# A change to a kernel

A Trainium2 kernel in raw Bass. Each change is traced through the code before it is run; then its result is given, and at the end why.

## The inputs

From the reference program:

~~~python
kernel_name = 'mk_recurrent_d1_jaxref_r4_cfdb0b'
_drawn_inputs = setup_inputs
def setup_inputs(seed: int=0):
    np.random.seed(seed)
    _w = jnp.asarray
    def _L0_attn_setup():
        import jax, jax.numpy as jnp
        import numpy as np
        B, T, D, H = (4, 512, 256, 16)
        HD = D // H
        def l2_norm(x, eps=1e-12):
            return x / jnp.maximum(jnp.linalg.norm(x, axis=-1, keepdims=True), eps)
        key = jax.random.key(seed)
        ks = jax.random.split(key, 11)
        std = 0.02
        w = lambda k, shape: jax.random.normal(k, shape, jnp.float32) * std
        return dict(x=jax.random.normal(ks[0], (B, T, D), jnp.float32), Wq=w(ks[1], (D, D)), Wk=w(ks[2], (D, D)), Wv=w(ks[3], (D, D)), Wgamma=w(ks[4], (D, H)), Wf1=w(ks[5], (D, HD)), Wf2=w(ks[6], (HD, D)), Wog1=w(ks[7], (D, HD)), Wog2=w(ks[8], (HD, D)), norm_w=jnp.ones((D,), jnp.float32), Wo=w(ks[9], (D, D)))
    _L0_attn_in = _L0_attn_setup()
    def _L0_ffn_setup():
        import jax, jax.numpy as jnp
        import numpy as np
        B, S, D = (2, 512, 256)
        E, K, DFF = (8, 2, 4 * 256)
        EPS_GATE = 1e-08
        EPS_LN = 1e-05
        key = jax.random.key(seed)
        ks = jax.random.split(key, 4)
        scaled = lambda k, shape, fan: jax.random.normal(k, shape, jnp.float32) / np.sqrt(fan).astype(np.float32)
        return {'x': jax.random.normal(ks[0], (B, S, D), jnp.float32), 'Wg': scaled(ks[1], (D, E), D), 'bg': jnp.zeros((E,), jnp.float32), 'W1': scaled(ks[2], (E, D, DFF), D), 'b1': jnp.zeros((E, DFF), jnp.float32), 'W2': scaled(ks[3], (E, DFF, D), DFF), 'b2': jnp.zeros((E, D), jnp.float32), 'gamma': jnp.ones((D,), jnp.float32), 'beta': jnp.zeros((D,), jnp.float32)}
    _L0_ffn_in = _L0_ffn_setup()
    _d = {'L0_attn_x': _L0_attn_in['x'], 'L0_attn_Wq': _L0_attn_in['Wq'], 'L0_attn_Wk': _L0_attn_in['Wk'], 'L0_attn_Wv': _L0_attn_in['Wv'], 'L0_attn_Wgamma': _L0_attn_in['Wgamma'], 'L0_attn_Wf1': _L0_attn_in['Wf1'], 'L0_attn_Wf2': _L0_attn_in['Wf2'], 'L0_attn_Wog1': _L0_attn_in['Wog1'], 'L0_attn_Wog2': _L0_attn_in['Wog2'], 'L0_attn_norm_w': _L0_attn_in['norm_w'], 'L0_attn_Wo': _L0_attn_in['Wo'], 'L0_ffn_Wg': _L0_ffn_in['Wg'], 'L0_ffn_bg': _L0_ffn_in['bg'], 'L0_ffn_W1': _L0_ffn_in['W1'], 'L0_ffn_b1': _L0_ffn_in['b1'], 'L0_ffn_W2': _L0_ffn_in['W2'], 'L0_ffn_b2': _L0_ffn_in['b2'], 'L0_ffn_gamma': _L0_ffn_in['gamma'], 'L0_ffn_beta': _L0_ffn_in['beta']}
    _x0 = _d['L0_attn_x']
    _d['L0_attn_x'] = jax.random.normal(jax.random.fold_in(jax.random.key(seed), 1), (8, 512, 256), dtype=_x0.dtype)
    del _x0
    return _d
def setup_inputs(seed=0):
    import zlib
    import numpy as np
    out = dict(_drawn_inputs(seed))
    spreads = {'L0_attn_norm_w': (1.0, 0.2),
     'L0_ffn_bg': (0.0, 0.1),
     'L0_ffn_b1': (0.0, 0.365),
     'L0_ffn_b2': (0.0, 0.1),
     'L0_ffn_gamma': (1.0, 0.2),
     'L0_ffn_beta': (0.0, 0.404)}
    factors = {'L0_attn_Wgamma': 8.0,
     'L0_attn_Wf1': 8.0,
     'L0_attn_Wf2': 8.0,
     'L0_attn_Wog1': 8.0,
     'L0_attn_Wog2': 8.0}
    for name, (base, spread) in spreads.items():
        noise = np.random.default_rng([zlib.crc32(name.encode()), seed]).standard_normal(out[name].shape)
        drawn = base * np.exp(spread * noise) if base else spread * noise
        out[name] = jnp.asarray(drawn.astype(out[name].dtype))
    for name, factor in factors.items():
        out[name] = (out[name] * factor).astype(out[name].dtype)
    return out
~~~

## The kernel

This version passes the check below. Parts that the changes do not touch are left out, as marked.

~~~python
from contextlib import ExitStack
import concourse.bass as bass
from concourse import mybir
F32 = mybir.dt.float32
ALU = mybir.AluOpType
ACT = mybir.ActivationFunctionType
AX = mybir.AxisListType
P = 128
B, T, D = 8, 512, 256
H, HD = 16, 16
E, DFF = 8, 1024
KC = D // P
# ... lines 13 to 20 stand in the diff
RING = 16
NP = RING // 2
NCH = T // RING
# ... lines 24 to 29 left out
RS = 4
OB = 6
SL = 4
FR = 16
XW = D + 2
HEAD = 4
WOVEN = NCH - 4
LAG = 5
STATS = ((0, 4), (4, 8), (8, 16), (16, 24), (24, 32))
NORMS = tuple((q, q + 4) for q in range(0, NT - 4, 4)) + ((NT - 4, NT - 1), (NT - 1, NT))
GM = 4
# ... lines 41 to 48 stand in the diff
    ctx = ExitStack()
    with ctx:
        def sb(name, shape):
            return ctx.enter_context(nc.sbuf_tensor(name, shape, F32))
        def ps(name, shape):
            return ctx.enter_context(nc.psum_tensor(name, shape, F32))
        def sem(name):
            return ctx.enter_context(nc.semaphore(name))
# ... lines 57 to 63 stand in the diff
        tri = sb("tri", [P, P])
        ones = sb("ones", [P, P])
        zero = sb("zero", [ZP, ZR * XW])
        w_kq = sb("w_kq", [P, KC, 2 * D])
        w_vgg = sb("w_vgg", [P, KC, D + H + E])
# ... lines 69 to 73 left out
        w1_sb = [wts[:, 2 * n * KC * DFF:(2 * n + 1) * KC * DFF].rearrange("p (c n) -> p c n", c=KC) for n in range(2)]
        w2_sb = [wts[:, (2 * n + 1) * KC * DFF:(2 * n + 2) * KC * DFF].rearrange("p (m n) -> p m n", m=FC)
# ... lines 76 to 82 stand in the diff
        nmean = sb("nmean", [P, NT])
        var = sb("var", [P, NT])
# ... lines 85 to 88 left out
        logits = sb("logits", [P, NT, E])
        gw = sb("gw", [P, 5, NT, E])
        gs = sb("gs", [P, 6, NT])
        down8 = sb("down8", [P, E])
        xTs = [sb(f"xTs{n}", [P, KC, P]) for n in range(2)]
        t1 = [sb(f"t1_{n}", [2 * HD, P]) for n in range(2)]
        work = sb("work", [P, 32 * D])
        rec = work[:, 0:RS * H * REC].rearrange("p (u h c) -> p u h c", u=RS, h=H)
# ... lines 97 to 104 stand in the diff
        gam = sb("gam", [P, 2, H])
        hT = work[:, 0:FC * MT].rearrange("p (m t) -> p m t", m=FC)
        o2 = FC * MT
        xg = [work[:, o2 + n * MH * XW:o2 + (n + 1) * MH * XW].rearrange("p (s d) -> p s d", s=MH) for n in range(2)]
        o3 = o2 + 2 * MH * XW
        ysb = [work[:, o3 + n * MH * D:o3 + (n + 1) * MH * D].rearrange("p (s d) -> p s d", s=MH) for n in range(2)]
# ... lines 111 to 119 left out
        etab = ctx.enter_context(nc.sbuf_tensor("etab", [P, NM], mybir.dt.int32))
# ... lines 121 to 131 left out
        yab = wts[:, 0:o4].rearrange("p (r c g d) -> p r c g d", r=YR, c=2, g=GM)
        yn = wts[:, o4:o4 + 2 * GM * D].rearrange("p (u d) -> p u d", u=2 * GM)
        rbh = sb("rbh", [P, RB, RING, REC])
# ... lines 135 to 142 left out
        obh = sb("obh", [P, OB, RING, HD])
        psA = [ps(f"psA{n}", [P, 512]) for n in range(2)]
        psB = [ps(f"psB{n}", [P, 512]) for n in range(2)]
        psF = [ps(f"psF{n}", [P, 512]) for n in range(2)]
        psT = [ps(f"psT{n}", [P, 512]) for n in range(2)]
        sums = [psF[0], psF[1]]
        home_a = psT[1][:, 0:RING * HD].rearrange("p (t k) -> p t k", t=RING)
        home_u = psB[1][:, 0:4 * HD].rearrange("p (r j v) -> p r j v", r=2, j=2)
# ... lines 151 to 160 stand in the diff
        s_pool0 = sem("s_pool0")
        s_id = sem("s_id")
# ... lines 163 to 174 left out
        s_Fp = sem("s_Fp")
        s_sg = sem("s_sg")
# ... lines 177 to 183 stand in the diff
        s_ss = sem("s_ss")
        s_ssm = sem("s_ssm")
        s_fg = sem("s_fg")
        s_ng = sem("s_ng")
        s_kn = sem("s_kn")
# ... lines 189 to 195 stand in the diff
        s_sel = sem("s_sel")
        s_cnt = sem("s_cnt")
        s_slot = sem("s_slot")
        s_zero = sem("s_zero")
        s_gate1 = sem("s_gate1")
# ... lines 201 to 206 stand in the diff
        s_xg = [sem(f"s_xg{n}") for n in range(2)]
        s_xgT = sem("s_xgT")
# ... lines 209 to 212 left out
        s_y = sem("s_y")
# ... lines 214 to 221 left out
        s_yl = [sem(f"s_yl{n}") for n in range(YR)]
# ... lines 223 to 227 left out
        s_rb = [sem(f"s_rb{n}") for n in range(RB)]
        s_pp = sem("s_pp")
        s_prep = sem("s_prep")
        s_chain = sem("s_chain")
        s_dec = sem("s_dec")
# ... lines 233 to 241 stand in the diff
        s_fp = sem("s_fp")
        s_fr = sem("s_fr")
# ... lines 244 to 248 left out
        s_xl = [sem(f"s_xl{n}") for n in range(SL)]
        s_res = sem("s_res")
        s_out = [sem(f"s_out{n}") for n in range(SL)]
        x_v = x.rearrange("b (n t) d -> n b t d", t=RING)
        out_v = out.rearrange("b (n t) d -> n b t d", t=RING)
# ... lines 254 to 257 left out
        xs_z = xs_d.rearrange("(n p r) d -> n p (r d)", p=ZP, r=ZR)
        xs_v = xs_d.rearrange("(t s p) d -> t p s d", s=MH, p=P)
# ... lines 260 to 266 stand in the diff
                step(n, n, True, False)
            with eng.Fori(1, NT // s - 1) as turn:
# ... lines 269 to 271 left out
                step(n, n % s, False, True)
        def prepared(c):
# ... lines 274 to 279 stand in the diff
            n, u = g % NP, g // NP % RB
            eng.tensor_tensor(decayed[:, :, :], state[:, g % SR, :, :], over_v(rbh[:, u, 2 * n, F_:F_ + HD]),
                              ALU.mult).then_inc(s_dec, 1)
        def read_left(eng, g):
            n, u = (g - 1) % NP, (g - 1) // NP % RB
            eng.tensor_tensor(prod_q[:, g % SR, 0, :, 0:HD], state[:, g % SR, :, :],
                              over_v(rbh[:, u, 2 * n + 1, Q_:Q_ + HD]), ALU.mult).then_inc(s_q, 1)
        def read_found(eng, g):
            n, u = g % NP, g // NP % RB
            eng.tensor_tensor(prod_q[:, g % SR, 1, :, 0:HD], state[:, g % SR, :, :],
                              over_v(rbh[:, u, 2 * n, Q_:Q_ + HD]), ALU.mult).then_inc(s_q, 1)
# ... lines 291 to 297 left out
        def _(sp):
            def load_x(g):
                for n in range(*STATS[g]):
                    sp.dma_start(x_acc[:, n, 0:D], x_v[n]).then_inc(s_x[g], 16)
            load_x(0)
            for n, w in enumerate((wf1, wog1)):
                sp.dma_start(w_low[:, :, n * HD:(n + 1) * HD], w.rearrange("(c p) n -> p c n", p=P)).then_inc(s_w, 16)
            for n, w in enumerate((wk, wq)):
                sp.dma_start(w_kq[:, :, n * D:(n + 1) * D], w.rearrange("(c p) n -> p c n", p=P)).then_inc(s_w, 16)
            for w, lo, hi in ((wv, 0, D), (wgamma, D, D + H), (wg, D + H, D + H + E)):
                sp.dma_start(w_vgg[:, :, lo:hi], w.rearrange("(c p) n -> p c n", p=P)).then_inc(s_w, 16)
            sp.wait_ge(s_pool0, 1)
            for n, w in enumerate((wf2, wog2)):
                sp.dma_start(w_up[n * HD:(n + 1) * HD, n * D:(n + 1) * D], w).then_inc(s_w, 16)
            sp.dma_start(bg_bc[:, :], bg.partition_broadcast(P)).then_inc(s_w, 16)
            for g in range(1, len(STATS)):
                load_x(g)
            sp.dma_start(wo_sb[:, :, :], wo.rearrange("(c p) n -> p c n", p=P)).then_inc(s_c, 16)
# ... lines 316 to 330 stand in the diff
                sp.dma_start(rec_w[n], rec[:, u4, :, :].rearrange("p h c -> p (h c)")).then_inc(s_recd[u4], 16)
# ... lines 332 to 340 stand in the diff
                spill(n)
                if n < RB:
                    sp.wait_ge(s_recd[n % RS], 16)
# ... lines 344 to 350 stand in the diff
                store_chunk(c)
            for c in range(3, WOVEN - 1):
                next_chunk(c)
# ... lines 354 to 369 stand in the diff
                sp.dma_start(fx[:, n % SL, :], x_v[n]).then_inc(s_xl[n % SL], 16)
            def store(n):
                sp.wait_ge(s_res, n + 1)
                sp.dma_start(out_v[n], fx[:, n % SL, :]).then_inc(s_out[n % SL], 16)
            for n in range(2):
                fetch(n)
            for s in range((NCH - WOVEN) * NP):
                if s + 2 < NT - 1:
                    fetch(s + 2)
                if s >= LAG + 1:
# ... lines 380 to 392 stand in the diff
                store(n)
                if n + 3 < NT:
                    fetch_x(n + 3)
            for u in range(SL):
                sp.wait_ge(s_out[u], 16 * (NT // SL))
        @block.gpsimd
        def _(pool):
            pool.memset(w_up[:, :], 0.0).then_inc(s_pool0, 1)
            pool.memset(zero[:, :], 0.0).then_inc(s_pool0, 1)
            pool.iota(x_acc[:, :, D + 1], [[P, NT]], base=0, channel_multiplier=1,
                      allow_small_or_imprecise_dtypes=True).then_inc(s_pool0, 1)
# ... lines 404 to 409 stand in the diff
            pool.memset(neghalf[:, :], -0.5).then_inc(s_id, 1)
            for row, first, step in ((down8, E, -1), (thr, 0, MT), (tidx, 0, 1)):
# ... lines 412 to 414 left out
            pool.affine_select(out=ident[:, :], in_=ident[:, :], compare_op=ALU.not_equal, fill=1.0,
# ... lines 416 to 424 left out
            def factors(n, u, first, last):
                pool.wait_ge(s_f2, n + 1)
                pool.wait_ge(s_gam, n + 1)
                pool.tensor_tensor(f2[:, u, :].rearrange("p (h c) -> p h c", h=H), f2[:, u, :].rearrange("p (h c) -> p h c", h=H),
                                   gam[:, u, :].unsqueeze(2).broadcast_to([P, H, HD]), ALU.mult).then_inc(s_fg, 1)
# ... lines 430 to 434 left out
                pool.tensor_tensor(rinv[:, u, :], ssm[:, u, :], neghalf[:, 0:H], ALU.pow).then_inc(s_ng, 1)
# ... lines 436 to 445 left out
            pool.wait_ge(s_gate1, 1)
            pool.tensor_copy(idx[:, :], slot[:, :, :].rearrange("p t c -> p (t c)")).then_inc(s_idx, 1)
            pool.wait_ge(s_idx, 1)
            def scatter(n, c):
                pool.indirect_dma_start(xs_d, bass.IndirectOffsetOnAxis(idx[:, 2 * n + c:2 * n + c + 1], 0),
                                        x_acc[:, n, :], None).then_inc(s_sc, 16)
# ... lines 452 to 454 left out
            pool.tensor_copy(x_acc[:, :, D], gs[:, 4, :]).then_inc(s_idx, 1)
            pool.tensor_scalar(x_acc[:, :, D + 1], x_acc[:, :, D + 1], float(NT * P), None, ALU.add).then_inc(s_idx, 1)
# ... lines 457 to 476 left out
            def spreads(j):
                lo, hi = 2 * j, 2 * j + 2
                pool.wait_ge(s_sq, hi)
                pool.tensor_scalar(ysq[:, lo:hi], ysq[:, lo:hi], 1.0 / D, EPS, ALU.mult, ALU.add).then_inc(s_yp, 1)
# ... lines 481 to 485 left out
            def products(g):
# ... lines 487 to 490 left out
                if n == 0 and c > SHARED:
                    pool.wait_ge(s_pp, 3 * (c - SHARED))
                decay(pool, g)
                pool.wait_ge(s_o, 2 * (g - SR) + 1)
# ... lines 495 to 505 left out
            def sum_up(n):
                pool.wait_ge(s_xl[n % SL], 16 * (n // SL + 1))
                pool.wait_ge(s_sgm, n + 1)
                pool.tensor_tensor(fx[:, n % SL, :], fx[:, n % SL, :], f_sg[:, n % SL, :], ALU.add).then_inc(s_res, 1)
            def prepare_part(c, part):
                u, done = c % RB, 3 * (c - SHARED - 1)
                rows = rbh[:, u, :, :].rearrange("p (n j) c -> p n (j c)", j=2)
# ... lines 513 to 520 stand in the diff
                if part == 1:
                    pool.wait_ge(s_pp, done + 1)
                    pool.tensor_tensor(qa, qa, both(F_), ALU.mult).then_inc(s_pp, 1)
                if part == 2:
                    pool.wait_ge(s_pp, done + 2)
                    pool.tensor_tensor(fk, fk, both(REC + F_), ALU.mult).then_inc(s_pp, 1)
            number(0)
            landed = 0
            for g in range(SHARED * NP, T // 2):
                products(g)
                ready = LAND0 + landed // MH * LAND_STEP
                if landed < NM * MH and (g - SHARED * NP) * PAIR_STEP + LAND0 >= ready or g >= WOVEN * NP - 1:
                    while landed < NM * MH:
                        t, q = divmod(landed, MH)
                        land(t, q)
                        if q == 0 and t + 1 < NM:
                            number(t + 1)
# ... lines 538 to 545 stand in the diff
                        if s == hi - 1 and s < NT - 1:
                            out_scales(q)
# ... lines 548 to 551 left out
            for n in range((NCH - WOVEN) * NP - LAG - 1, NT):
# ... lines 553 to 556 left out
        def _(act):
            def normal(n):
                act.wait_ge(s_rstd, n + 1)
                act.activation(x_acc[:, n, 0:D], x_acc[:, n, 0:D], ACT.Identity, bias=shift[:, bass.ds(n, 1)],
                               scale=rstd[:, bass.ds(n, 1)]).then_inc(s_xn, 1)
# ... lines 562 to 568 left out
            def heads(row):
                return row.rearrange("p (h c) -> p h c", h=H)
            def silus(n, u4, first, last):
# ... lines 572 to 578 left out
                act.activation(t1[u][:, :], psT[u][0:2 * HD, D:D + P], ACT.Copy).then_inc(s_t1, 1)
# ... lines 580 to 584 left out
                act.activation(sg[:, u, :], psA[u][:, :], ACT.Sigmoid).then_inc(s_sg, 1)
                act.wait_ge(s_Bp, n + 1)
# ... lines 587 to 599 stand in the diff
                if not (first and u == 0):
                    act.wait_ge(s_ss, n)
                act.activation(heads(ksq), rec[:, u4, :, K_:K_ + HD], ACT.Square).then_inc(s_ksq, 1)
# ... lines 603 to 605 left out
            per_tile(act, silus, RS)
            act.wait_ge(s_gt, 1)
            act.activation(gw[:, 0, :, :], gw[:, 0, :, :], ACT.Exp).then_inc(s_exp, 1)
            act.wait_ge(s_b1t, 1)
            act.activation(b1_sb[:, :], psT[0][:, 0:E * FC], ACT.Copy).then_inc(s_b1, 1)
            act.wait_ge(s_c, 16 * N_C)
# ... lines 612 to 623 stand in the diff
                act.dma_start(w1_sb[v][:, :, :], w1_v[e]).then_inc(s_w1d[v], 16)
            def load_w2(e, v):
                act.dma_start(w2_sb[v][:, :, :], w2_v[e]).then_inc(s_w2d[v], 16)
            def load_rows(t, v):
                act.dma_start(xg[v][:, :, :], xs_v[t]).then_inc(s_xg[v], 16)
            def turn_rows(t, v):
                act.wait_ge(s_xgT, t + 1)
                act.activation(xgT[:, :, :], psT[0][:, :].rearrange("p (c t) -> p c t", c=KC), ACT.Copy).then_inc(s_xgs, 1)
            def expert_tile(t, v, first, last):
                e = act.value_load(etab[0:1, bass.ds(t, 1)], min_val=0, max_val=E - 1)
                for m in range(FC):
                    act.wait_ge(s_h, t * (FC // 2) + (m // 2 + 1))
                    act.activation(hT[:, m, :], psA[m // 2 % 2][:, m % 2 * MT:(m % 2 + 1) * MT], ACT.Gelu,
                                   bias=b1_sb[:, bass.ds(e * FC + m, 1)]).then_inc(s_hb, 1)
# ... lines 638 to 642 left out
                for q in range(MH):
                    act.wait_ge(s_y, t * MH + (q + 1))
                    if not first:
                        act.wait_ge(s_yd[v], (t // 2) * (16 * MH))
                    act.activation(ysb[v][:, q, :], psF[q][:, 0:D], ACT.Copy, scale=xg[v][:, q, D:D + 1]).then_inc(s_ys, 1)
# ... lines 648 to 670 left out
            def load_y(g):
                for c in range(2):
                    act.dma_start(yab[:, g % YR, c, :, :], y_v[c, g]).then_inc(s_yl[g % YR], 16)
            def summed(n):
                return sums[n // 2 % 2][:, n % 2 * D:(n % 2 + 1) * D]
            def moments(j):
                lo, hi = 2 * j, 2 * j + 2
                act.wait_ge(s_yab, j + 1)
                for n in range(lo, hi):
                    if j > 0:
                        act.wait_ge(s_sq, n - 1)
                    act.activation(junk[:, n % 2, :], summed(n), ACT.Copy, accum_out=ysum[:, n:n + 1]).then_inc(s_sum, 1)
# ... lines 683 to 736 left out
        def _(pe):
            def turn(n, u, first):
# ... lines 739 to 741 left out
                for c in range(KC):
                    mm = pe.transpose(psT[u][:, c * P:(c + 1) * P], x_acc[:, n, c * P:(c + 1) * P], ident[:, :])
                mm.then_inc(s_T, 1)
            def project(n, u, first, last):
# ... lines 746 to 748 left out
                for c in range(KC):
                    mm = pe.matmul(psT[u][0:2 * HD, D:D + P], w_low[:, c, :], xTs[u][:, c, :],
                                   start=(c == 0), stop=(c == KC - 1))
                mm.then_inc(s_L, 1)
                if not first:
                    pe.wait_ge(s_kq, n - 1)
                for c in range(KC):
                    mm = pe.matmul(psA[u][:, :], xTs[u][:, c, :], w_kq[:, c, :], start=(c == 0), stop=(c == KC - 1))
                mm.then_inc(s_A, 1)
# ... lines 758 to 760 left out
                for c in range(KC):
                    mm = pe.matmul(psB[u][:, 0:D + H + E], xTs[u][:, c, :], w_vgg[:, c, :],
                                   start=(c == 0), stop=(c == KC - 1))
# ... lines 764 to 770 stand in the diff
            pe.wait_ge(s_w, 16 * N_W)
            for n in range(NT):
                project(n, n % 2, n < 2, n == NT - 1)
            pe.wait_ge(s_c, 16 * N_C)
            pe.transpose(psT[0][:, 0:E * FC], b1_rows[:, :], ident[0:E * FC, 0:E * FC]).then_inc(s_b1t, 1)
            pe.wait_ge(s_kq, NT)
            pe.wait_ge(s_lg, NT)
            pe.wait_ge(s_sel, 1)
# ... lines 779 to 785 stand in the diff
                    for q in range(MH):
                        mm = pe.transpose(psT[0][:, c * MT + q * P:c * MT + (q + 1) * P],
                                          xg[v][:, q, c * P:(c + 1) * P], ident[:, :])
                mm.then_inc(s_xgT, 1)
            def expert_tile(t, v, nth, last):
# ... lines 791 to 793 left out
                for m in range(FC):
                    if m % 2 == 0:
                        pe.wait_ge(s_hb, t * FC + (m + 2))
                    for c in range(KC):
                        mm = pe.matmul(psA[m // 2 % 2][:, m % 2 * MT:(m % 2 + 1) * MT], w1_sb[v][:, c, m * P:(m + 1) * P],
                                       xgT[:, c, :], start=(c == 0), stop=(c == KC - 1))
                    if m % 2 == 1:
# ... lines 801 to 816 stand in the diff
                    expert_tile(tp * 2 + v, v, tp, False)
            expert_tile(NM - 1, 0, (NM - 1) // 2, True)
            def add_experts(j):
                g = j // 2
                pe.wait_ge(s_yl[g % YR], 32 * (g // YR + 1))
# ... lines 822 to 830 stand in the diff
                if j > 1:
# ... lines 832 to 834 left out
                for c in range(KC):
                    for n in range(2 * j, 2 * j + 2):
                        mm = pe.transpose(psT[0][:, (2 * c + n % 2) * P:(2 * c + n % 2 + 1) * P],
                                          yn[:, n % (2 * GM), c * P:(c + 1) * P], ident[:, :])
                mm.then_inc(s_yT, 1)
            def turn_back(j):
# ... lines 841 to 843 left out
                for n in range(2):
                    for c in range(KC):
                        mm = pe.transpose(psB[0][:, n * D + c * P:n * D + (c + 1) * P], gT[:, j % 2, c, n * P:(n + 1) * P],
                                          ident[:, :])
                mm.then_inc(s_gB, 1)
            def out_rows(n):
# ... lines 850 to 853 left out
                for c in range(KC):
                    mm = pe.transpose(psT[0][:, c * P:(c + 1) * P], f_on[:, n % FR, c * P:(c + 1) * P], ident[:, :])
                mm.then_inc(s_oT, 1)
# ... lines 857 to 859 left out
                for c in range(KC):
                    mm = pe.matmul(psA[v][:, 0:D], oTs[v][:, c, :], wo_sb[:, c, :], start=(c == 0), stop=(c == KC - 1))
                mm.then_inc(s_s, 1)
# ... lines 863 to 874 left out
        def _(dve):
            def spread(lo, hi, count, at):
# ... lines 877 to 880 left out
                dve.tensor_tensor(lt[:, 0, 0:n], me, mo, ALU.add).then_inc(count, 1)
                dve.tensor_tensor(lt[:, 2, 0:n], ve, vo, ALU.add).then_inc(count, 1)
                dve.wait_ge(count, at + 1)
                dve.scalar_tensor_tensor(out=lt[:, 1, 0:n], in0=lt[:, 1, 0:n], scalar=D / 4.0, in1=lt[:, 1, 0:n],
                                         op0=ALU.mult, op1=ALU.mult).then_inc(count, 1)
                dve.wait_ge(count, at + 2)
                dve.tensor_scalar(nmean[:, lo:hi], lt[:, 0, 0:n], -0.5, None, ALU.mult).then_inc(count, 1)
                dve.wait_ge(count, at + 4)
                dve.tensor_tensor(lt[:, 2, 0:n], lt[:, 2, 0:n], lt[:, 1, 0:n], ALU.add).then_inc(count, 1)
                dve.wait_ge(count, at + 6)
# ... lines 891 to 898 left out
            def heads(row):
                return row.rearrange("p (h c) -> p h c", h=H)
            def sides(row):
                return row.rearrange("p (s h c) -> p h s c", s=2, h=H)
            def silu(n):
                u, u4 = n % 2, n % RS
                dve.wait_ge(s_sg, n + 1)
                if n >= RS:
                    dve.wait_ge(s_recd[u4], (n // RS) * 16)
                dve.tensor_tensor(rec[:, u4, :, K_:K_ + 2 * HD].rearrange("p h (s c) -> p h s c", s=2), sides(psA[u][:, :]),
                                  sides(sg[:, u, :]), ALU.mult).then_inc(s_kq, 1)
            def square_sums(n):
                u = n % 2
                dve.wait_ge(s_v, n + 1)
                dve.tensor_tensor(logits[:, n, :], psB[u][:, D + H:D + H + E], bg_bc[:, :], ALU.add).then_inc(s_lg, 1)
# ... lines 914 to 916 left out
                dve.tensor_reduce(ss[:, u, :], heads(ksq), AX.X, ALU.add).then_inc(s_ss, 1)
            def scale_k(n):
                u, u4 = n % 2, n % RS
                dve.wait_ge(s_ng, n + 1)
                dve.tensor_tensor(rec[:, u4, :, K_:K_ + HD], rec[:, u4, :, K_:K_ + HD],
                                  rinv[:, u, :].unsqueeze(2).broadcast_to([P, H, HD]), ALU.mult).then_inc(s_kn, 1)
            def scale_a(n):
                u, u4 = n % 2, n % RS
                dve.wait_ge(s_kn, n + 1)
                dve.wait_ge(s_fg, n + 1)
                dve.scalar_tensor_tensor(out=rec[:, u4, :, A_:A_ + HD], in0=rec[:, u4, :, K_:K_ + HD], scalar=-1.0,
                                         in1=heads(f2[:, u, :]), op0=ALU.mult, op1=ALU.mult).then_inc(s_rec, 1)
            def route():
                wide = [P, NT, E]
                def over_e(v):
                    return gs[:, v, :].unsqueeze(2).broadcast_to(wide)
                rank = down8[:, :].unsqueeze(1).broadcast_to(wide)
                done = [0]
                def link(ins):
                    ins.then_inc(s_dG, 1)
                    done[0] += 1
                    dve.wait_ge(s_dG, done[0])
                ex, pr, m1, rest_, m2 = (gw[:, i, :, :] for i in range(5))
# ... lines 940 to 942 left out
                dve.tensor_tensor(ex, logits[:, :, :], over_e(0), ALU.subtract).then_inc(s_gt, 1)
# ... lines 944 to 947 left out
                def largest(values, top, at, mask):
# ... lines 949 to 952 left out
                    link(dve.tensor_tensor(mask, rank, over_e(at), ALU.is_equal))
                largest(pr, 2, 3, m1)
                link(dve.scalar_tensor_tensor(out=rest_.rearrange("p t e -> p (t e)"), in0=m1.rearrange("p t e -> p (t e)"),
                                              scalar=-2.0, in1=pr.rearrange("p t e -> p (t e)"), op0=ALU.mult, op1=ALU.add))
                largest(rest_, 4, 5, m2)
                dve.tensor_tensor(sel.rearrange("p (t e) -> p t e", e=E), m1, m2, ALU.add).then_inc(s_sel, 1)
                link(dve.tensor_tensor(gs[:, 0, :], gs[:, 2, :], gs[:, 4, :], ALU.add))
                link(dve.tensor_scalar(gs[:, 0, :], gs[:, 0, :], 1e-8, None, ALU.add))
# ... lines 961 to 967 stand in the diff
                    link(dve.tensor_tensor_scan(cum[:, :, e], ones[:, 0:NT], tot[:, :, e], 0.0, ALU.mult, ALU.add))
                link(dve.tensor_tensor(cmp16[:, :, :], cum[:, NT - 1, :].unsqueeze(2).broadcast_to([P, E, B * T // MT]),
                                       thr[:, :].unsqueeze(1).broadcast_to([P, E, B * T // MT]), ALU.is_gt))
                link(dve.tensor_reduce(nte[:, 0, :], cmp16[:, :, :], AX.X, ALU.add))
                link(dve.tensor_tensor_scan(nte[:, 1, :], ones[:, 0:E], nte[:, 0, :], 0.0, ALU.mult, ALU.add))
                link(dve.tensor_tensor(nte[:, 2, :], nte[:, 1, :], nte[:, 0, :], ALU.subtract))
                link(dve.tensor_scalar(nte[:, 2, :], nte[:, 2, :], float(MT), None, ALU.mult))
                link(dve.tensor_tensor(cum[:, :, :], cum[:, :, :], tot[:, :, :], ALU.subtract))
                link(dve.tensor_tensor(cum[:, :, :], cum[:, :, :], psT[0][:, 0:NT * E].rearrange("p (t e) -> p t e", e=E), ALU.add))
                link(dve.tensor_tensor(cum[:, :, :], cum[:, :, :], nte[:, 2, :].unsqueeze(1).broadcast_to(wide), ALU.add))
                for c, mask in enumerate((m1, m2)):
                    link(dve.tensor_tensor(mask, mask, cum[:, :, :], ALU.mult))
                    link(dve.tensor_reduce(slot[:, :, c], mask, AX.X, ALU.add))
                across = [P, NM, E - 1]
                link(dve.tensor_tensor(cmpt[:, :, :], tidx[:, :].unsqueeze(2).broadcast_to(across),
# ... lines 983 to 993 stand in the diff
                dve.wait_ge(s_fb, hi)
                spread(lo, hi, s_fs, 6 * q)
                dve.tensor_scalar(var[:, lo:hi], lt[:, 2, 0:hi - lo], 1.0 / D, EPS, ALU.mult, ALU.add).then_inc(s_fv, 1)
            def gated(n):
                dve.wait_ge(s_s, n + 1)
                dve.wait_ge(s_g2, n + 1)
                if n >= SL:
                    dve.wait_ge(s_res, n - SL + 1)
                dve.tensor_tensor(f_sg[:, n % SL, :], psA[n % 2][:, 0:D], x_acc[:, n, 0:D], ALU.mult).then_inc(s_sgm, 1)
            def prepare(c, u):
# ... lines 1004 to 1013 left out
                dve.tensor_tensor(home[:, :, 1, :] if c >= SHARED else a2, a2, f1, ALU.mult).then_inc(s_prep, 1)
                dve.tensor_tensor(q1, q1, f1, ALU.mult).then_inc(s_prep, 1)
                dve.tensor_tensor(k1, k1, f2_, ALU.mult).then_inc(s_prep, 1)
                dve.tensor_reduce(pair[:, :, :], cross[:, :, :, :], AX.X, ALU.add).then_inc(s_prep, 1)
# ... lines 1018 to 1022 left out
            def prepared_rows(c, u):
                dve.wait_ge(s_pp, 3 * (c - SHARED))
                dve.wait_ge(s_chain, c * NP * CHAIN)
                dve.tensor_copy(home_a, rbh[:, u, :, A_:A_ + HD]).then_inc(s_prep, 1)
                dve.tensor_copy(prod_a[:, :, :, :, HD].rearrange("p n j v -> p (n j) v"), rbh[:, u, :, V_:V_ + HD])\
                    .then_inc(s_prep, 1)
                dve.tensor_reduce(pair[:, :, :], cross[:, :, :, :], AX.X, ALU.add).then_inc(s_prep, 1)
# ... lines 1030 to 1032 left out
            def sum_row(g, side):
# ... lines 1034 to 1037 left out
                if row % RING == 0 and c >= OB:
                    dve.wait_ge(s_od[c % OB], c // OB * 16)
                dve.tensor_reduce(obh[:, c % OB, row % RING, :], prod_q[:, g % SR, side, :, :], AX.X, ALU.add).then_inc(s_o, 1)
            def two_steps(g, tile=None, out_tile=None):
                n, u, par = g % NP, g // NP % RB, g % 2
                homed = g // NP >= SHARED
# ... lines 1044 to 1047 left out
                out1 = home_o if homed else outer[:, 0, :, :]
                coef = home_a[:, 2 * n:2 * n + 2, :] if homed else rbh[:, u, 2 * n:2 * n + 2, A_:A_ + HD]
# ... lines 1050 to 1057 stand in the diff
                if not shared(g):
                    decay(dve, g)
                elif g > 2:
                    sum_row(g - 2, 0)
                dve.wait_ge(s_chain, done + 1)
                if homed:
                    for j, side in enumerate((u1, raw)):
                        dve.tensor_reduce(side, prod_a[:, n, j, :, :], AX.X, ALU.add).then_inc(s_chain, 1)
                else:
                    dve.tensor_reduce(ubuf[:, par, :, :], prod_a[:, n, :, :, :], AX.X, ALU.add).then_inc(s_chain, 2)
# ... lines 1068 to 1073 left out
                dve.wait_ge(s_chain, done + 3)
                dve.scalar_tensor_tensor(out=u2, in0=u1, scalar=pair[:, 1, n:n + 1], in1=raw, op0=ALU.mult, op1=ALU.add)\
                    .then_inc(s_chain, 1)
                dve.tensor_tensor(out1, over_v(rbh[:, u, 2 * n, K_:K_ + HD]), over_k(u1), ALU.mult).then_inc(s_chain, 1)
                dve.wait_ge(s_chain, done + 4)
# ... lines 1079 to 1084 left out
                dve.wait_ge(s_chain, done + 5)
                dve.wait_ge(s_dec, g + 1)
                dve.tensor_tensor(out1, decayed[:, :, :], out1, ALU.add).then_inc(s_chain, 1)
# ... lines 1088 to 1094 left out
                dve.wait_ge(s_chain, done + 7)
                dve.tensor_tensor(new, out1, outer[:, 1, :, :], ALU.add).then_inc(s_chain, 1)
# ... lines 1097 to 1103 left out
            def chunk(c, u, slots=None, outs=None):
                dve.wait_ge(s_rb[u], c // RB * 16 + 16)
                if c == SHARED:
                    dve.wait_ge(s_v, NT)
                    dve.wait_ge(s_gam, NT)
                if c <= SHARED:
                    prepare(c, u)
                else:
                    prepared_rows(c, u)
# ... lines 1113 to 1118 stand in the diff
            in_stats(1)
            dve.wait_ge(s_w, 16 * N_W)
            for n in range(HEAD):
# ... lines 1122 to 1132 left out
            for c in range(NCH):
                chunk(c, c % RB, HEAD + c * NP if c < 4 else None, (c - WOVEN) * NP if c >= WOVEN else None)
            dve.wait_ge(s_chain, T // 2 * CHAIN + 1)
            read_left(dve, T // 2)
            for g in (T // 2 - 2, T // 2 - 1):
# ... lines 1138 to 1146 stand in the diff
_INS = ['L0_attn_x', 'L0_attn_Wq', 'L0_attn_Wk', 'L0_attn_Wv', 'L0_attn_Wgamma', 'L0_attn_Wf1', 'L0_attn_Wf2',
        'L0_attn_Wog1', 'L0_attn_Wog2', 'L0_attn_norm_w', 'L0_attn_Wo', 'L0_ffn_Wg', 'L0_ffn_bg', 'L0_ffn_W1',
# ... lines 1149 to 1168 left out
~~~

## The check

Each version is built for the chip and then run in the instruction-level simulator with its race detector on. The run must end, and the outputs must be finite and agree with the reference within bounds. A version can fail by a data race, a semaphore race, a deadlock, NaN or inf, wrong values, a read of memory that it has not written, or a refusal by the build. The simulator fills memory that was never written with NaN and refuses most reads of bytes that still belong to an earlier tile.

## Change 1, to the kernel above

~~~diff
--- before.py
+++ after.py
@@ -13,8 +13,8 @@
 FC = DFF // P
 NT = B * T // P
 NTB = T // P
-REC = 5 * HD
-A_, F_, K_, Q_, V_ = (HD * n for n in range(5))
+REC = 6 * HD
+A_, F_, O_, K_, Q_, V_ = (HD * n for n in range(6))
 MT = 256
 MH = MT // P
 NM = (2 * B * T - E) // MT + E
@@ -41,8 +41,9 @@
 YR = 3
 SR = 4
 RB = 3
+GATED = 3
 SHARED = 7
-LAND0, LAND_STEP = 390.0, 16.46
+LAND0, LAND_STEP = 390.0, 14.8
 PAIR_STEP = 3.83
 def build(nc, x, wq, wk, wv, wgamma, wf1, wf2, wog1, wog2, norm_w, wo,
           wg, bg, w1, b1, w2, b2, gamma, beta, out):
@@ -57,7 +58,6 @@
         rec_d = nc.dram_tensor("rec_d", [NCH, RING, B, H, REC], F32, kind="Internal").ap()
         xs_d = nc.dram_tensor("xs_d", [NM * MT, XW], F32, kind="Internal").ap()
         y_d = nc.dram_tensor("y_d", [2 * NT * P + ZP * ZR, D], F32, kind="Internal").ap()
-        og_d = nc.dram_tensor("og_d", [NT, P, D], F32, kind="Internal").ap()
         o_d = nc.dram_tensor("o_d", [NCH, RING, B, D], F32, kind="Internal").ap()
         x_acc = sb("x_acc", [P, NT, XW])
         ident = sb("ident", [P, P])
@@ -76,7 +76,8 @@
                  for n in range(2)]
         b1_rows = sb("b1_rows", [E * FC, P])
         b1_sb = sb("b1_sb", [P, E * FC])
-        b2_sb = sb("b2_sb", [1, E, D])
+        b2_sb = sb("b2_sb", [4 * E, 4, D])
+        cwT = sb("cwT", [4 * E, NT // 4, P])
         bg_bc = sb("bg_bc", [P, E])
         gb = sb("gb", [P, 2, KC])
         stats = sb("stats", [P, NT, 6])
@@ -97,8 +98,7 @@
         o1 = RS * H * REC
         sg = work[:, o1:o1 + 4 * D].rearrange("p (u n) -> p u n", u=2)
         f2 = work[:, o1 + 4 * D:o1 + 6 * D].rearrange("p (u n) -> p u n", u=2)
-        ogs = work[:, o1 + 6 * D:o1 + 10 * D].rearrange("p (u n) -> p u n", u=RS)
-        ksq = work[:, o1 + 10 * D:o1 + 11 * D]
+        ksq = work[:, o1 + 6 * D:o1 + 7 * D]
         ss = sb("ss", [P, 2, H])
         ssm = sb("ssm", [P, 2, H])
         rinv = sb("rinv", [P, 2, H])
@@ -151,10 +151,9 @@
         home_o = psB[1][:, 4 * HD:4 * HD + HD * HD].rearrange("p (v k) -> p v k", v=HD)
         oTs = xTs
         sel = gw[:, 0, :, :].rearrange("p t e -> p (t e)")
-        b2_flat = b2_sb[:, :, :].rearrange("a e n -> a (e n)")
         f_on = work[:, 0:FR * D].rearrange("p (u d) -> p u d", u=FR)
-        fog, fx, f_sg = (work[:, (FR + n * SL) * D:(FR + (n + 1) * SL) * D].rearrange("p (u d) -> p u d", u=SL)
-                         for n in range(3))
+        fx, f_sg = (work[:, (FR + n * SL) * D:(FR + (n + 1) * SL) * D].rearrange("p (u d) -> p u d", u=SL)
+                    for n in range(2))
         s_x = [sem(f"s_x{n}") for n in range(len(STATS))]
         s_w = sem("s_w")
         s_c = sem("s_c")
@@ -177,7 +176,6 @@
         s_gam = sem("s_gam")
         s_v = sem("s_v")
         s_f = sem("s_f")
-        s_og = sem("s_og")
         s_f2 = sem("s_f2")
         s_kq = sem("s_kq")
         s_ksq = sem("s_ksq")
@@ -189,7 +187,6 @@
         s_lg = sem("s_lg")
         s_rec = sem("s_rec")
         s_recd = [sem(f"s_recd{n}") for n in range(RS)]
-        s_ogd = [sem(f"s_ogd{n}") for n in range(RS)]
         s_gt = sem("s_gt")
         s_exp = sem("s_exp")
         s_dG = sem("s_dG")
@@ -201,6 +198,9 @@
         s_idx = sem("s_idx")
         s_sc = sem("s_sc")
         s_b1t = sem("s_b1t")
+        s_cw = sem("s_cw")
+        s_cwT = sem("s_cwT")
+        s_cws = sem("s_cws")
         s_b1 = sem("s_b1")
         s_w1d = [sem(f"s_w1d{n}") for n in range(2)]
         s_w2d = [sem(f"s_w2d{n}") for n in range(2)]
@@ -233,9 +233,9 @@
         s_q = sem("s_q")
         s_pad = sem("s_pad")
         s_o = sem("s_o")
+        s_og = sem("s_og")
         s_od = [sem(f"s_od{n}") for n in range(OB)]
         s_fl = [sem(f"s_fl{n}") for n in range(SL)]
-        s_mul = sem("s_mul")
         s_fb = sem("s_fb")
         s_fs = sem("s_fs")
         s_fv = sem("s_fv")
@@ -260,7 +260,7 @@
         y_v = y_d[0:2 * NT * P, :].rearrange("(c g n p) d -> c g p n d", c=2, n=GM, p=P)
         w1_v = w1.rearrange("e (c p) n -> e p c n", p=P)
         w2_v = w2.rearrange("e (m p) n -> e p m n", p=P)
-        N_W, N_C = 10, 9
+        N_W, N_C = 10, 12
         block = ctx.enter_context(nc.Block())
         def per_tile(eng, step, s=2):
             for n in range(s):
@@ -274,6 +274,9 @@
             return 8 * min(c + 1, SHARED + 1) + (c >= SHARED) + 3 * max(0, c - SHARED)
         def shared(g):
             return g // NP >= SHARED
+        def gate_outputs(eng, c):
+            eng.tensor_tensor(obh[:, c % OB, :, :], obh[:, c % OB, :, :], rbh[:, c % RB, :, O_:O_ + HD], ALU.mult)\
+                .then_inc(s_og, 1)
         def over_v(row):
             return row.unsqueeze(1).broadcast_to([P, HD, HD])
         def decay(eng, g):
@@ -316,15 +319,14 @@
             for c in range(KC):
                 sp.dma_start(nw[:, c:c + 1], norm_w.rearrange("(p a) -> p a", a=1)[c * P:(c + 1) * P]).then_inc(s_c, 16)
             sp.dma_start(b1_rows[:, :], b1.rearrange("e (m p) -> (e m) p", p=P)).then_inc(s_c, 16)
-            sp.dma_start(b2_sb[:, :, :], b2.rearrange("(a e) n -> a e n", a=1)).then_inc(s_c, 16)
+            sp.wait_ge(s_pool0, 5)
+            for n in range(4):
+                sp.dma_start(b2_sb[n * E:(n + 1) * E, n, :], b2).then_inc(s_c, 16)
             for v, vec in enumerate((gamma, beta)):
                 for c in range(KC):
                     sp.dma_start(gb[:, v, c:c + 1], vec.rearrange("(p a) -> p a", a=1)[c * P:(c + 1) * P]).then_inc(s_c, 16)
-            sp.wait_ge(s_pool0, 4)
             def spill(n):
                 u4 = n % RS
-                sp.wait_ge(s_og, n + 1)
-                sp.dma_start(og_d[n], ogs[:, u4, :]).then_inc(s_ogd[u4], 16)
                 sp.wait_ge(s_rec, n + 1)
                 sp.wait_ge(s_f, n + 1)
                 sp.wait_ge(s_v, n + 1)
@@ -332,9 +334,10 @@
             def load_chunk(c, u):
                 sp.dma_start(rbh[:, u, :, :], rec_r[c]).then_inc(s_rb[u], 16)
             def store_chunk(c):
+                sp.wait_ge(s_og, c + 1)
                 sp.dma_start(o_w[c], obh[:, c % OB, :, :]).then_inc(s_od[c % OB], 16)
             def next_chunk(c):
-                sp.wait_ge(s_o, (c + 1) * RING)
+                sp.wait_ge(s_og, c + 1)
                 sp.wait_ge(s_recd[(c + RB) % RS], 16 * ((c + RB) // RS + 1))
                 load_chunk(c + RB, c % RB)
             for n in range(NT):
@@ -344,7 +347,7 @@
                     load_chunk(n, n)
                 if n < ZN:
                     sp.dma_start(xs_z[n], zero[:, :]).then_inc(s_zero, 16)
-                done, at = divmod(n - HEAD + 1, NP)
+                done, at = divmod(n - HEAD - GATED, NP)
                 if at == 0 and done > 0:
                     next_chunk(done - 1)
             for c in range(3):
@@ -354,16 +357,13 @@
                 store_chunk(c)
             for u in range(2):
                 sp.wait_ge(s_yd[u], 16 * MH * ((NM + 1 - u) // 2))
-            for u in range(RS):
-                sp.wait_ge(s_ogd[u], 16 * (NT // RS))
             def fetch(n):
                 sp.wait_ge(s_od[n % OB], 16 * (n // OB + 1))
                 if n >= FR:
                     sp.wait_ge(s_oT, n - FR + 1)
                 if n >= SL:
-                    sp.wait_ge(s_mul, n - SL + 1)
+                    sp.wait_ge(s_fb, n - SL + 1)
                 sp.dma_start(f_on[:, n % FR, :], o_r[n]).then_inc(s_fl[n % SL], 16)
-                sp.dma_start(fog[:, n % SL, :], og_d[n]).then_inc(s_fl[n % SL], 16)
             def fetch_x(n):
                 if n >= SL:
                     sp.wait_ge(s_out[n % SL], 16 * (n // SL))
@@ -380,13 +380,12 @@
                     store(s - LAG - 1)
                 if s + 2 >= LAG:
                     fetch_x(s + 2 - LAG)
-                if s % NP == 0:
+                if s % NP == GATED:
                     c = WOVEN + s // NP - 1
-                    sp.wait_ge(s_o, (c + 1) * RING)
+                    sp.wait_ge(s_og, c + 1)
                     if c + RB < NCH:
                         load_chunk(c + RB, c % RB)
                     store_chunk(c)
-            sp.wait_ge(s_o, NCH * RING)
             store_chunk(NCH - 1)
             fetch(NT - 1)
             for n in range((NCH - WOVEN) * NP - LAG - 1, NT):
@@ -404,6 +403,7 @@
             pool.wait_ge(s_pool0, 3)
             pool.iota(zero[:, :].rearrange("p (r d) -> p r d", r=ZR)[:, :, D + 1], [[1, ZR]], base=2 * NT * P,
                       channel_multiplier=ZR, allow_small_or_imprecise_dtypes=True).then_inc(s_pool0, 1)
+            pool.memset(b2_sb[:, :, :], 0.0).then_inc(s_pool0, 1)
             pool.memset(ident[:, :], 0.0).then_inc(s_id, 1)
             pool.memset(tri[:, :], 1.0).then_inc(s_id, 1)
             pool.memset(ones[:, :], 1.0).then_inc(s_id, 1)
@@ -513,8 +513,8 @@
                 wide = [P, NP, 2, HD]
                 def both(column):
                     return rows[:, :, column:column + HD].unsqueeze(2).broadcast_to(wide)
-                qa = rows[:, :, Q_:Q_ + 4 * HD].rearrange("p n (s w) -> p n s w", s=2)[:, :, :, 0:HD]
-                fk = rows[:, :, F_:F_ + 2 * HD].rearrange("p n (s w) -> p n s w", s=2)
+                qa = rows[:, :, Q_:2 * REC - Q_].rearrange("p n (s w) -> p n s w", s=2)[:, :, :, 0:HD]
+                fk = rows[:, :, F_:2 * K_ - F_].rearrange("p n (s w) -> p n s w", s=2)[:, :, :, 0:HD]
                 if part == 0:
                     pool.wait_ge(s_rb[u], c // RB * 16 + 16)
                     pool.tensor_tensor(cross.rearrange("p s n k -> p n s k"), qa, both(K_), ALU.mult).then_inc(s_pp, 1)
@@ -538,8 +538,11 @@
                         landed += 1
                         if g < WOVEN * NP - 1:
                             break
-                if 3 <= g % NP < 6 and g // NP + 1 < NCH:
-                    prepare_part(g // NP + 1, g % NP - 3)
+                if g % NP == GATED and g // NP > SHARED:
+                    pool.wait_ge(s_o, g // NP * RING)
+                    gate_outputs(pool, g // NP - 1)
+                if 4 <= g % NP < 7 and g // NP + 1 < NCH:
+                    prepare_part(g // NP + 1, g % NP - 4)
                 s = g - WOVEN * NP
                 if s >= 0:
                     for q, (lo, hi) in enumerate(NORMS):
@@ -587,13 +590,12 @@
                 if not first:
                     act.wait_ge(s_rec, n - 1)
                 if not no_record:
-                    act.wait_ge(s_ogd[u4], (n // RS) * 16)
                     act.wait_ge(s_recd[u4], (n // RS) * 16)
                 act.activation(gam[:, u, :], psB[u][:, D:D + H], ACT.Sigmoid).then_inc(s_gam, 1)
                 act.activation(rec[:, u4, :, V_:V_ + HD], heads(psB[u][:, 0:D]), ACT.Copy).then_inc(s_v, 1)
                 act.wait_ge(s_Fp, n + 1)
-                act.activation(rec[:, u4, :, F_:F_ + HD], heads(psF[u][:, 0:D]), ACT.Sigmoid).then_inc(s_f, 1)
-                act.activation(ogs[:, u4, :], psF[u][:, D:2 * D], ACT.Sigmoid).then_inc(s_og, 1)
+                act.activation(rec[:, u4, :, F_:F_ + 2 * HD].rearrange("p h (s c) -> p s h c", s=2),
+                               psF[u][:, :].rearrange("p (s h c) -> p s h c", s=2, h=H), ACT.Sigmoid).then_inc(s_f, 1)
                 act.wait_ge(s_f, n + 1)
                 act.activation(heads(f2[:, u, :]), rec[:, u4, :, F_:F_ + HD], ACT.Square).then_inc(s_f2, 1)
                 act.wait_ge(s_kq, n + 1)
@@ -612,12 +614,14 @@
             act.activation(wo_sb[:, 0, :], wo_sb[:, 0, :], ACT.Copy, scale=nw[:, 0:1]).then_inc(s_hb, 4)
             act.activation(wo_sb[:, 1, :], wo_sb[:, 1, :], ACT.Copy, scale=nw[:, 1:2]).then_inc(s_ys, 2)
             act.wait_ge(s_b1, 1)
+            act.wait_ge(s_cwT, 1)
+            for n in range(2):
+                act.activation(cwT[:, 4 * n:4 * n + 4, :].rearrange("p n t -> p (n t)"), psA[n][0:4 * E, :], ACT.Copy)\
+                    .then_inc(s_cws, 1)
             act.wait_ge(s_slot, 2)
             act.wait_ge(s_rec, NT)
             for u in range(RS):
                 act.wait_ge(s_recd[u], 16 * (NT // RS))
-            for u in range(RS):
-                act.wait_ge(s_ogd[u], 16 * (NT // RS))
             def expert_of(t):
                 return act.value_load(etab[0:1, bass.ds(t, 1)], min_val=0, max_val=E - 1)
             def load_w1(e, v):
@@ -764,7 +768,7 @@
                 mm.then_inc(s_Bp, 1)
                 pe.wait_ge(s_t1, n + 1)
                 if not first:
-                    pe.wait_ge(s_og, n - 1)
+                    pe.wait_ge(s_f, n - 1)
                 pe.matmul(psF[u][:, :], t1[u][:, :], w_up[:, :], start=True, stop=True).then_inc(s_Fp, 1)
             pe.wait_ge(s_id, 9)
             turn(0, 0, True)
@@ -779,7 +783,13 @@
             pe.wait_ge(s_b1, 1)
             pe.matmul(psT[0][:, 0:NT * E], tri[:, :], sel, start=True, stop=True).then_inc(s_cnt, 1)
             pe.matmul(psT[1][:, 0:NT * E], ones[:, :], sel, start=True, stop=True).then_inc(s_cnt, 1)
+            pe.wait_ge(s_cw, 1)
+            for n in range(NT // 4):
+                mm = pe.transpose(psA[n // 4][0:4 * E, n % 4 * P:(n % 4 + 1) * P],
+                                  gw[:, 1, 4 * n:4 * n + 4, :].rearrange("p t e -> p (t e)"), ident[:, :])
+            mm.then_inc(s_cwT, 1)
             pe.wait_ge(s_slot, 2)
+            pe.wait_ge(s_cws, 2)
             def turn_rows(t, v, nth):
                 pe.wait_ge(s_xg[v], nth * 16 + 16)
                 for c in range(KC):
@@ -801,16 +811,14 @@
                         mm.then_inc(s_h, 1)
                 if not last:
                     turn_rows(t + 1, 1 - v, nth + v)
-                e = pe.value_load(etab[0:1, bass.ds(t, 1)], min_val=0, max_val=E - 1)
                 for q in range(MH):
                     pe.wait_ge(s_ys, t * MH + (q + 1))
                     for m in range(FC):
                         if q == 0:
                             pe.wait_ge(s_hb, t * FC + (m + 5))
-                        pe.matmul(psF[q][:, 0:D], hT[:, m, q * P:(q + 1) * P], w2_sb[v][:, m, :],
-                                  start=(m == 0), stop=False)
-                    pe.matmul(psF[q][:, 0:D], ones[0:1, :], b2_flat[:, bass.ds(e * D, D)], start=False, stop=True)\
-                        .then_inc(s_y, 1)
+                        mm = pe.matmul(psF[q][:, 0:D], hT[:, m, q * P:(q + 1) * P], w2_sb[v][:, m, :],
+                                       start=(m == 0), stop=(m == FC - 1))
+                    mm.then_inc(s_y, 1)
             turn_rows(0, 0, 0)
             with pe.Fori(0, (NM - 1) // 2) as tp:
                 for v in range(2):
@@ -822,9 +830,10 @@
                 if j >= 2:
                     pe.wait_ge(s_yn, 2 * (j - 1))
                 for n in range(2 * j, 2 * j + 2):
+                    total = sums[j % 2][:, n % 2 * D:(n % 2 + 1) * D]
+                    pe.matmul(total, cwT[:, n // 4, :], b2_sb[:, n % 4, :], start=True, stop=False)
                     for c in range(2):
-                        mm = pe.matmul(sums[j % 2][:, n % 2 * D:(n % 2 + 1) * D], ident[:, :], yab[:, g % YR, c, n % GM, :],
-                                       start=(c == 0), stop=(c == 1))
+                        mm = pe.matmul(total, ident[:, :], yab[:, g % YR, c, n % GM, :], start=False, stop=(c == 1))
                 mm.then_inc(s_yab, 1)
             def turn_y(j):
                 pe.wait_ge(s_yn, 2 * j + 2)
@@ -961,7 +970,11 @@
                 link(dve.reciprocal(gs[:, 0, :], gs[:, 0, :]))
                 link(dve.tensor_tensor(gs[:, 4, :], gs[:, 4, :], gs[:, 0, :], ALU.mult))
                 dve.wait_ge(s_xn, NT)
-                dve.tensor_tensor(x_acc[:, :, D], gs[:, 2, :], gs[:, 0, :], ALU.mult).then_inc(s_gate1, 1)
+                link(dve.tensor_tensor(gs[:, 2, :], gs[:, 2, :], gs[:, 0, :], ALU.mult))
+                dve.tensor_copy(x_acc[:, :, D], gs[:, 2, :]).then_inc(s_gate1, 1)
+                link(dve.tensor_tensor(pr, m1, over_e(2), ALU.mult))
+                link(dve.tensor_tensor(rest_, m2, over_e(4), ALU.mult))
+                dve.tensor_tensor(pr, pr, rest_, ALU.add).then_inc(s_cw, 1)
                 dve.wait_ge(s_cnt, 2)
                 link(dve.tensor_copy(tot[:, :, :], psT[1][:, 0:NT * E].rearrange("p (t e) -> p t e", e=E)))
                 for e in range(E):
@@ -983,11 +996,8 @@
                                        nte[:, 1, 0:E - 1].unsqueeze(1).broadcast_to(across), ALU.is_ge))
                 link(dve.tensor_reduce(etab_f[:, :], cmpt[:, :, :], AX.X, ALU.add))
                 dve.tensor_copy(etab[:, :], etab_f[:, :]).then_inc(s_slot, 2)
-            def gate_o(n):
-                dve.wait_ge(s_fl[n % SL], 32 * (n // SL + 1))
-                dve.tensor_tensor(f_on[:, n % FR, :], f_on[:, n % FR, :], fog[:, n % SL, :], ALU.mult).then_inc(s_mul, 1)
             def out_stats(n):
-                dve.wait_ge(s_mul, n + 1)
+                dve.wait_ge(s_fl[n % SL], 16 * (n // SL + 1))
                 dve.bn_stats(stats[:, n, :], f_on[:, n % FR, :]).then_inc(s_fb, 1)
             def out_spread(q):
                 lo, hi = NORMS[q]
@@ -1050,8 +1060,6 @@
                 done = g * CHAIN + 1
                 if tile is not None and tile < NT:
                     silu(tile)
-                if out_tile is not None and out_tile < NT - 1:
-                    gate_o(out_tile)
                 dve.wait_ge(s_chain, done)
                 dve.tensor_tensor(prod_a[:, n, :, :, 0:HD], old.unsqueeze(1).broadcast_to([P, 2, HD, HD]),
                                   coef.unsqueeze(2).broadcast_to([P, 2, HD, HD]), ALU.mult).then_inc(s_chain, 1)
@@ -1113,6 +1121,9 @@
                 for n in range(NP):
                     if slots is not None and slots + n == NT + 1:
                         route()
+                    if n == GATED and 0 < c <= SHARED:
+                        dve.wait_ge(s_o, c * RING)
+                        gate_outputs(dve, c - 1)
                     two_steps(c * NP + n, slots + n if slots is not None and slots + n <= NT else None,
                               outs + n if outs is not None else None)
             in_stats(0)
@@ -1138,9 +1149,10 @@
                 for side in range(2):
                     sum_row(g, side)
             sum_row(T // 2, 0)
+            dve.wait_ge(s_o, NCH * RING)
+            gate_outputs(dve, NCH - 1)
             for n in range((NCH - WOVEN) * NP - LAG, NT - 1):
                 gated(n)
-            gate_o(NT - 1)
             out_stats(NT - 1)
             out_spread(len(NORMS) - 1)
             gated(NT - 1)
~~~

### Trace

1. Hunks in order.
- REC 80→96, columns A 0, F 16, O 32, K 48, Q 64, V 80; `GATED = 3`; LAND_STEP 14.8.
- `og_d`, `ogs`, `fog`, `s_ogd`, `s_mul` and `gate_o` go. `s_og` is redefined, and `s_cw`, `s_cwT`, `s_cws` are added.
- b2_sb becomes [32,4,256] and cwT [32,8,128] is added. ksq, fx and f_sg move inside `work`.
- N_C 9→12; `gate_outputs` works on obh and rbh.
- SP: b2 DMAs, spill, next_chunk and fetch waits, woven trip at `s % NP == GATED`.
- Pool: b2 memset, qa/fk slices, gates issued in chunks above SHARED (each for the chunk before), parts moved to trips 4..6.
- ACT: one sigmoid for F and O, cwT copies.
- PE: waits on s_f, transposes to psA, expert bias matmul removed, bias added in `add_experts`.
- DVE: route weights, gate calls, out_stats waits on s_fl.

2. `work` layout. rec takes 4*16*96 = 6144 floats. sg reaches 7168, f2 7680, ksq 7936, and the limit is 8192. fx now starts at 4096 and ysb ends at 3080+1024 = 4104, so 8 floats overlap. Could fetch_x overwrite a y row being stored? SP first passes `sp.wait_ge(s_yd[u], ...)` for both slots, so the stores have read ysb. Lines 111 to 119 are left out.

3. SBUF growth. b2_sb goes from 8192 to 4096 bytes and cwT adds 4096, net zero. rbh grows by 3*16*16*4 = 3072 bytes. The full total cannot be formed, and the growth is small.

4. Pool slices. A pair of rows is 192 wide. qa is 64:128 split in two of 32, first 16 of each: 64..80 is Q of row 0 and 96..112 is A of row 1. fk is 16:80: 16..32 is F and 48..64 is K. O at 32..48 stays untouched, so the in-place products cannot spoil the gate. `K_:K_ + 2 * HD` still spans K and Q. The DVE's `prepare` is partly left out.

5. Sigmoid. The output is F_:F_+32 as (s h c), the input psF 512 columns as (s h c), so halves match F and O. ACT still waits `s_recd[u4]` before writing. Spill waits s_rec, s_f and s_v, which cover A/K/Q, F/O and V. PE's reuse of psF[u] waits `s_f, n - 1`, and that one instruction now reads both halves, so the dropped s_og wait loses nothing.

6. b2 load. s_pool0 counts w_up, zero, two iotas and the b2 memset: five. SP waits 5 before the four DMAs, so memset precedes data, and the old wait of 4 for `zero` is covered. s_c: 1 wo + 2 nw + 1 b1 + 4 b2 + 4 gb = 12 = N_C. PE and ACT wait `s_c, 16 * N_C`.

7. Combine weights. gs[2] is normalised and linked, then copied to x_acc. pr = m1*gs2 and rest_ = m2*gs4 are linked, and their sum raises s_cw. m1 and m2 are overwritten later, after the linked reads. Does later code write gw[:,1] while PE reads it? Printed lines write only m1 and m2. The placement of tot, cum and cmpt is left out.

8. PE transposes. Eight of [128,32] → psA[n//4][0:32, 128 columns]. psA's readers finished: PE passed `s_kq, NT`, and silu itself follows s_sg. The expert matmuls into psA come after `pe.wait_ge(s_cws, 2)`. Deadlock question: DVE issues s_cw before waiting s_cnt; PE issues both count matmuls before waiting s_cw; ACT waits s_cwT with s_b1 already raised, and then s_slot. No cycle forms.

9. Bias values. cwT row t*8+e holds the weight of tile 4k+t, expert e; b2_sb row t*8+e is nonzero only in slice t. Slice n%4 picks tile n's terms. Old output was gate*(y+b2) summed over two experts; new is gate*y plus gate*b2, equal. In the bank, `start=True` opens each half and two adds follow. The second half's start clears bits for the whole bank, but the first half is complete and its data stays, as the Trainium skill's PSUM page says of first_mm. The expert chain now stops at m = 7, with s_y on it.

10. Gate on DVE. The tail sums g = 254, 255 and row 511, and shared steps sum g-2; at g = 56 the sum of 54 side 0 shows unshared steps also lag by two. After step 8c+2 the sum of (8c, side 0) is issued, row 16c-1. For c = 1, `dve.wait_ge(s_o, 16)` before step 11 is met by already issued sums. c = 7 wants 112 and is met likewise.

11. Gate on Pool. g = 67 waits s_o >= 128, supplied by DVE step 66, which needs Pool only up to products(66). g = 251 waits 496, gating chunk 30. DVE gates 31 after 512. Chunks 0..6, 7..30 and 31 are covered once each. Pool's read of rbh O is ordered after the load through s_o, since DVE waited s_rb.

12. s_og has two incrementing engines. Can gate 7 stand in for gate 6? Pool's wait of 128 needs DVE sums issued after gate 6 in its FIFO. Can gate 31 stand in for 30? DVE's steps 252 on wait `s_dec, g + 1`, from Pool instructions issued after gate 30. The Trainium skill warns that Pool order is no barrier between cores; each core still takes its share in order and completion needs all eight, so a later Pool completion implies gate 30's shares are done.

13. rbh reuse. load_chunk(c+3) now waits s_og >= c+1, raised after s_o >= 16(c+1), so every former guarantee holds plus the O read. First loop: n-7 gives next_chunk(0), (1), (2) at n = 15, 23, 31. Gate 0 sits at DVE slot 15, gate 1 at 23, gate 2 at 31. Chunk 3 starts at slot 28, after SP's n = 15. Chunk 4 is loaded at n = 23. scale_a(31) needs no later chunk load from SP.

14. Woven SP trips: s = 3, 11, 19, 27 handle c = 27..30 and load 30 and 31 in the first two. Chunk 30 is needed by Pool's part 0 at s = 12. Before its wait at s = 3, SP has issued fetch(5) and fetch_x(0), so DVE and Pool can reach the gate. fetch(30) at s = 28 follows store 30 at s = 27. store_chunk(31) waits 32, which DVE reaches without fetch(31).

15. s_fl: one DMA per fetch, so out_stats waits 16*(n//4+1); n = 31 gives 128. Refill waits s_fb n-3, raised after the previous wait on that slot, so two fetches never share a count. obh rows are rewritten only after s_od, whose store follows s_og.

16. Landing pace: the last ready is 390+38*14.8 = 952, near g = 203, before 223. A land waits on experts, which need from Pool and DVE only steps issued before that land.

17. Weighing. The riskiest new access is SP's reload of rbh while the O columns are read by two different engines; `sp.wait_ge(s_og, c + 1)` with the s_o wait before each gate closes it. Remaining doubt lies in left-out aliases, leftover uses of the old column widths, and the unformed space total. The forecast is a pass.

Verdict before the run: it passes the check (chance of passing: 82 in 100).

### Result

The version passed the check.

## Why change 1 passed

A near version failed with a semaphore race:

~~~text
SemaphoreRace: DVE (I-12040) waits for semaphore $201 s_fl0 >= 16, which can be met by SP (I-406) (incremented it to 16) and also by SP (I-414) (incremented it to 32): on hardware the wait may pass after either.
~~~

From that version to this one:

~~~diff
--- before.py
+++ after.py
@@ -362,4 +362,6 @@
                 if n >= FR:
                     sp.wait_ge(s_oT, n - FR + 1)
+                if n >= SL:
+                    sp.wait_ge(s_fb, n - SL + 1)
                 sp.dma_start(f_on[:, n % FR, :], o_r[n]).then_inc(s_fl[n % SL], 16)
             def fetch_x(n):
~~~

The change moves gating off the fetched rows and drops `s_mul`, so `fetch` loses its old wait `sp.wait_ge(s_mul, n - SL + 1)`. Each `s_fl[n % SL]` serves every fourth tile: `fetch(0)` raises s_fl0 to 16, `fetch(4)` to 32. DVE waits `16 * (n // SL + 1)`, which is 16 for tile 0.

`sp.wait_ge(s_fb, n - SL + 1)` keeps these apart. `fetch(4)` needs s_fb >= 1, and `bn_stats` of tile 0 raises that only after DVE passed its s_fl0 wait. The near version lacks exactly these two lines. Its message names a wait for 16 that I-406 (to 16) and I-414 (to 32) can both meet; likely these are the f_on DMAs of tiles 0 and 4.

The other waits in `fetch` do not replace it. `s_od` concerns stored chunks, and `s_oT` starts at n = 16 and protects the 16 f_on slots, not the four semaphores.

The rule comes from the message, and the Trainium skill's DMA page supports it: with two DMAs in flight on one semaphore, the later one's early engine completions can fill the count. On a chip, DVE could then read rows of tile 0 that had not landed (not run).

The trace in hindsight. Step 15 decided it: "Refill waits s_fb n-3, raised after the previous wait on that slot", with one DMA per fetch and 128 for tile 31. The near run confirms that this wait matters. Step 17 names the rbh reload as the riskiest access; the near run puts a tested break at s_fl instead, which step 15 had already closed. Steps 2, 4, 7 and 16 rest partly on left-out lines, as does step 14's claim that DVE and Pool reach the gate. The pass settles, for the checker, the doubts of step 17 about aliases, old column widths and the space total.

To carry over. When a change removes an intermediate instruction whose semaphore paced DMA refills, check that the new consumer's semaphore still holds the next DMA on the same completion semaphore until the earlier wait has passed or the increments it counts have landed, even where the data slots are more numerous than the semaphores.
